# A change to a kernel

A Trainium2 kernel in Tile for eight cores. Each change is traced through the code before it is run; then its result is given, and at the end why.

## The inputs

From the reference program:

~~~python
kernel_name = 'mk_adaln_d1_jaxref_r8_7c9596'
~~~

The reference program's inputs, by name, type and shape, before any split over the cores:

~~~text
L0_attn_x: bfloat16 [4, 1024, 128]
L0_attn_W_q: bfloat16 [128, 128]
L0_attn_W_k: bfloat16 [128, 128]
L0_attn_W_v: bfloat16 [128, 128]
L0_attn_W_o: bfloat16 [128, 128]
L0_attn_gn_weight: bfloat16 [128]
L0_attn_gn_bias: bfloat16 [128]
L0_ffn_router_w: bfloat16 [8, 128]
L0_ffn_router_b: bfloat16 [8]
L0_ffn_w1: bfloat16 [8, 512, 128]
L0_ffn_b1: bfloat16 [8, 512]
L0_ffn_w2: bfloat16 [8, 128, 512]
L0_ffn_b2: bfloat16 [8, 128]
L0_ffn_ln_w: bfloat16 [128]
L0_ffn_ln_b: bfloat16 [128]
L0_c: bfloat16 [4, 128]
L0_wmod: bfloat16 [128, 768]
~~~

## The kernel

This version passes the check below. Parts that the changes do not touch are left out, as marked.

~~~python
import numpy as np
import ml_dtypes
import concourse.bass as bass
import concourse.tile as tile
from concourse import mybir
BF = mybir.dt.bfloat16
F32 = mybir.dt.float32
U32 = mybir.dt.uint32
ALU = mybir.AluOpType
ACT = mybir.ActivationFunctionType
ENG = mybir.EngineType
RG = [list(range(8))]
AX = ("core_a", "core_b", "hbm")
NH, DH, T = 16, 8, 512
def input_shard_spec():
    return {
        "L0_attn_x": (("core_a", "core_b"), "hbm", None),
        "L0_c": (("core_a", "core_b"), None),
        "L0_ffn_w1": (AX, None, None),
        "L0_ffn_w2": (AX, None, None),
    }
def _consts():
    gam = 1.0 - 2.0 ** (-5.0 - np.arange(NH, dtype=np.float64))
    gch = np.repeat(gam, DH)
    p = np.arange(128)
    i = np.arange(T)
    ident = np.eye(128)
    qtab = gch[:, None] ** i[None, :] / np.sqrt(DH)
# ... lines 29 to 31 left out
    bd = (p[:, None] // 8 == p[None, :] // 8).astype(float)
    hm = ((p // 8) % 4)[:, None] == np.arange(4)[None, :]
    iota8 = np.broadcast_to(np.arange(8.0), (128, 8))
    zf = np.eye(128)
    zf[0, :] = -1.0
    zf[:, 0] = 0.0
    sel = np.zeros((128, 8, 128))
    sel[np.arange(8), np.arange(8), 0] = 1.0
    ca = np.concatenate([ident, mask, bd, iota8], 1).astype(ml_dtypes.bfloat16)
    cb = np.concatenate([qtab, vtab.reshape(128, 512)], 1).astype(ml_dtypes.bfloat16)
    bdg = bd * (gch**T)[:, None]
    cf = np.concatenate([bd / 16.0, bdg, hm.astype(float)], 1).astype(np.float32)
    cc = np.concatenate([zf, sel.reshape(128, 1024)], 1).astype(ml_dtypes.bfloat16)
    return ca, cb, cf, cc
def kernel(tc: tile.TileContext, ins: dict, outs: list) -> None:
    with tc.manual_schedule(
        engines={ENG.PE, ENG.DVE, ENG.Activation, ENG.Pool, ENG.SP}
    ):
        _body(tc, ins, outs)
def _body(tc, ins, outs):
    from contextlib import ExitStack
    nc = tc.nc
    x = ins["L0_attn_x"]
    out = outs[0]
    tabs = _consts()
    ca_d, cb_d, cf_d, cz_d = (
        nc.inline_tensor(t, name=f"tabs_{i}") for i, t in enumerate(tabs)
    )
    V, S_, PE, G = nc.vector, nc.scalar, nc.tensor, nc.gpsimd
    XAX = mybir.AxisListType.X
    with ExitStack() as es:
        pool = es.enter_context(tc.sbuf_pool(name="sb", bufs=1))
        work = es.enter_context(tc.sbuf_pool(name="wk", bufs=4))
        ps = es.enter_context(tc.psum_pool(name="ps", bufs=1))
        def sb(shape, dt, name):
            return pool.tile(shape, dt, name=name)
        def bank(b, shape, dt, name):
            return ps.tile(shape, dt, name=name, tag=f"bank{b}", bufs=1)
        w_mine = sb([128, 2, 512], BF, "w_mine")
        w1_all = sb([128, 8, 512], BF, "w1_all")
        w2_all = sb([128, 8, 512], BF, "w2_all")
        sx_mine = sb([128, 8], F32, "sx_mine")
        sx_all = sb([128, 18, 8], F32, "sx_all")
        st_mine = sb([128, 2], F32, "st_mine")
        st_all = sb([128, 8, 2], F32, "st_all")
        o_mine = sb([128, 4, 128], BF, "o_mine")
        o_all = [sb([128, 8, 256], BF, f"o_all{h}") for h in range(2)]
        x_own = sb([128, 4, 128], BF, "x_own")
        w1n = sb([128, 4, 128], BF, "w1n")
        w2n = sb([128, 512], BF, "w2n")
        wn = sb([128, 4, 128], BF, "wn")
        cat = sb([128, 328], BF, "cat")
        cbt = sb([128, 1024], BF, "cbt")
        czt = sb([128, 1152], BF, "czt")
        cft = sb([128, 260], F32, "cft")
        rwn = sb([8, 128], BF, "rwn")
        c_col = sb([128, 1], BF, "c_col")
        gn_col = sb([128, 2], BF, "gn_col")
        wmod = sb([128, 768], BF, "wmod")
        b1n = sb([8, 512], BF, "b1n")
        b1p = sb([128, 4, 512], BF, "b1p")
        b2n = sb([8, 128], BF, "b2n")
        rb = sb([1, 8], BF, "rb")
        lnw = sb([128, 128], BF, "lnw")
        lnb = sb([128, 128], BF, "lnb")
        vz = sb([128, 4, 4, 128], BF, "vz")
        eps5 = sb([128, 1], F32, "eps5")
        eps12 = sb([128, 1], F32, "eps12")
        mhalf = sb([128, 2], F32, "mhalf")
        xn2 = sb([128, 4, 128], BF, "xn2")
        sink = sb([128, 1], F32, "sink")
        def col(ap):
            return ap.rearrange("o c -> c o")
        vpid = V.partition_id()
        pslot = V.snap((vpid & 6) + 9 - (vpid & 1) * 9)
        cc = es.enter_context(
            tc.collective(
                replica_groups=RG,
                shared_outs=[
                    w1_all[:], w2_all[:], sx_all[:, 0:8, :], st_all[:],
                    o_all[0][:], o_all[1][:],
                ],
                sems=6,
            )
        )
        es.enter_context(nc.allow_non_contiguous_dma(reason="columns of 128"))
        sync = nc.sync
        sync.dma_start(out=x_own[:], in_=x[0].rearrange("(p n) c -> p n c", n=4))
# ... lines 120 to 132 stand in the diff
        G.dma_start(out=gn_col[:, 1:2], in_=col(ins["L0_attn_gn_bias"][None, :]))
# ... lines 134 to 152 stand in the diff
        qtab, vtab = cbt[:, 0:512], cbt[:, 512:1024]
        gavg, bdg, hm = cft[:, 0:128], cft[:, 128:256], cft[:, 256:260]
# ... lines 155 to 167 stand in the diff
        sc_rep = sb([128, 2, 128], BF, "sc_rep")
        st1 = sb([128, 4, 6], F32, "st1")
# ... lines 170 to 175 stand in the diff
        V.bn_stats(st1[:, 3, :], x_own[:, 3, :])
        V.tensor_tensor(scf[:], th[:], c_col[:], ALU.mult)
        for n in range(2):
            V.bn_aggr(mv1[:, n, :], st1[:, n, :])
        V.tensor_copy(sc[:, 0:1], scf[:])
# ... lines 181 to 224 stand in the diff
            V.tensor_scalar(
                xn[:, n, :], x_own[:, n, :], mv1[:, n, 0:1], rs1[:, n : n + 1],
# ... lines 227 to 258 stand in the diff
            return bass.AP(
                tensor=zv.tensor, offset=zv.offset, ap=[list(zv.ap[0])] + mr + [[1, 8]]
            )
        for t in range(4):
            V.tensor_tensor(
                vz_view(t, 0, 128, "mr"),
                v_ps[:, t, :].rearrange("p (r m e) -> p m r e", r=4, m=4),
                vtab[:, t * 128 : (t + 1) * 128].rearrange(
                    "p (r m e) -> p m r e", r=4, m=4
# ... lines 268 to 273 stand in the diff
        def scores(tp, r, b):
            sp = bank(b, [128, 512], F32, f"sc{tp}{r}")
            sc_ps[tp, r] = sp
            return sp
        def score_mm(tp, rs):
            for w in range(2):
                for r in rs:
                    for s in range(2):
                        c = 4 * tp + 2 * w + s
                        PE.matmul(
                            sc_ps[tp, r][64 * s : 64 * s + 64, w * 256 : w * 256 + 256],
                            lhsT=kT[32 * r : 32 * r + 32, c * 64 : c * 64 + 64],
                            rhs=qm[32 * r : 32 * r + 32, c, :, :],
                            start=True, stop=True,
                        )
        def score_copy(tp, r):
            S_.copy(Ar[:, 4 * tp + r, :], sc_ps[tp, r][:])
        def score_mask(tp, r, direct=False):
            src = sc_ps[tp, r][:] if direct else Ar[:, 4 * tp + r, :]
            V.tensor_tensor(
                A[r][:, 2 * tp : 2 * tp + 2].rearrange("p w m i -> p (w m) i"),
                src.rearrange("p (w i) -> p w i", i=64),
                mask[:, None, :].to_broadcast([128, 8, 64]),
                ALU.mult,
            )
# ... lines 299 to 307 stand in the diff
                sts[c // 4][:, c % 4, :], lhsT=ktok[0:p1, t, :],
                rhs=vz_view(t, 0, p1, "rm"), start=start, stop=True,
                skip_group_check=True,
            )
        def states(c):
            for t in range(c // 2):
                st_mm(c, t, 128, c == 4 and t == 0)
            if c % 2:
# ... lines 316 to 322 stand in the diff
        )
        inc_x = cc.remote_dma_broadcast_einops(
# ... lines 325 to 364 stand in the diff
                yt, u = y[t // 2, s], t % 2
                c = 2 * t + s
                cs = slice(c * 64, c * 64 + 64)
                if c > 0:
                    PE.matmul(
                        yt[:, u, :], lhsT=S[:, c, :], rhs=qT[:, cs],
                        start=(u == 0), stop=False, skip_group_check=True,
                    )
                for m in range(4):
                    for r in range(4):
                        PE.matmul(
                            yt[32 * r : 32 * r + 32, u, :],
                            lhsT=vz[64 * s : 64 * s + 64, t, m, 32 * r : 32 * r + 32],
# ... lines 378 to 396 stand in the diff
            values(2 * a + 1)
            for s in range(2):
                PE.matmul(
                    y[a, s][:], lhsT=Sp[:], rhs=qv[:, a, s], start=False, stop=True,
                    skip_group_check=True,
                )
# ... lines 403 to 408 stand in the diff
            ALU.mult, ALU.add,
        )
# ... lines 411 to 480 stand in the diff
                rhs=st_all[:, bass.ds(pbase + k, 1), :].rearrange("p o f -> p (o f)"),
                start=(k == 0), stop=(k == 1),
            )
        gm = sb([128, 1], F32, "gm")
        nv = sb([128, 1], F32, "nv")
        rsg = sb([128, 1], F32, "rsg")
        V.tensor_copy(gm[:], gs[:, 0:1])
        V.scalar_tensor_tensor(nv[:], gm[:], gm[:], gs[:, 1:2], ALU.mult, ALU.subtract)
        S_.activation(rsg[:], nv[:], ACT.Sqrt, bias=eps5[:], scale=-1.0)
# ... lines 490 to 496 stand in the diff
                start=True, stop=False, skip_group_check=True,
            )
            PE.matmul(
# ... lines 500 to 516 stand in the diff
        h2T = sb([128, 4, 128], BF, "h2T")
        x2b = sb([128, 4, 128], F32, "x2b")
        def ln2_stats(h):
            hs = slice(2 * h, 2 * h + 2)
            for n in (2 * h, 2 * h + 1):
                V.bn_stats(st3[:, n, :], x2[h][:, n % 2, :])
            for n in (2 * h, 2 * h + 1):
                V.bn_aggr(mv3[:, n, :], st3[:, n, :])
            S_.activation(rs3[:, hs], mv3[:, hs, 1], ACT.Sqrt, bias=eps5[:])
# ... lines 526 to 532 stand in the diff
                    rs3[:, n : n + 1], ALU.subtract, ALU.mult,
                )
                PE.transpose(x2t[:, n % 2, :], xn2[:, n, :], ident)
            S_.copy(x2b[:, hs, :], x2[h][:])
            V.tensor_copy(h2T[:, hs, :], x2t[:])
# ... lines 538 to 553 stand in the diff
                        u[:, j, :], lhsT=wf[:, e, f * 128 : (f + 1) * 128],
                        rhs=h2T[:, 2 * h : 2 * h + 2, :], start=True, stop=True,
                    )
                S_.activation(g[:, 2 * k : 2 * k + 2, :], u[:], ACT.Gelu)
            return g
        vb = {}
# ... lines 560 to 566 stand in the diff
                        v[:], lhsT=g[:, f, w * 128 : (w + 1) * 128],
                        rhs=w2_all[:, e, f * 128 : (f + 1) * 128],
                        start=(f == 0), stop=(f == 3),
                    )
        def combine(i):
            h, e = order[i]
            for w in range(2):
                n = 2 * h + w
                if e == 0:
                    V.tensor_scalar(
                        acc[:, n, :], vb[i, w][:], cw[:, n, 0:1], None, ALU.mult
                    )
                else:
                    V.scalar_tensor_tensor(
                        acc[:, n, :], vb[i, w][:], cw[:, n, e : e + 1], acc[:, n, :],
                        ALU.mult, ALU.add,
                    )
        gs_ = [layer1(0)]
        ln2_apply(1)
# ... lines 586 to 592 stand in the diff
            )
        gs_.append(layer1(1))
# ... lines 595 to 608 stand in the diff
        for k in range(2):
            V.tensor_tensor(
# ... lines 611 to 636 stand in the diff
                    i_ps[:, w, :], lhsT=h2T[:, n, :], rhs=rrf[:, 0:128],
                    start=True, stop=False,
                )
                PE.matmul(
                    i_ps[:, w, :], lhsT=cwT[:, n * 128 : (n + 1) * 128], rhs=b2n[:],
# ... lines 642 to 647 stand in the diff
        z = sb([128, 4, 128], F32, "z")
        def finish_half(h):
            hs = slice(2 * h, 2 * h + 2)
            for n in (2 * h, 2 * h + 1):
                V.bn_stats(st4[:, n, :], acc[:, n, :])
            for n in (2 * h, 2 * h + 1):
                V.bn_aggr(mv4[:, n, :], st4[:, n, :])
            if h == 0:
                G.tensor_scalar(rs4[:, hs], mv4[:, hs, 1], 1e-12, None, ALU.add)
                G.tensor_tensor(rs4[:, hs], rs4[:, hs], mhalf[:], ALU.pow)
            else:
                S_.activation(rs4[:, hs], mv4[:, hs, 1], ACT.Sqrt, bias=eps12[:])
            for n in (2 * h, 2 * h + 1):
                V.scalar_tensor_tensor(
                    z[:, n, :], acc[:, n, :], mv4[:, n, 0:1], lwg[:],
                    ALU.subtract, ALU.mult,
                )
            if h == 1:
                V.reciprocal(rs4[:, hs], rs4[:, hs])
        def send_half(h):
            hs = slice(2 * h, 2 * h + 2)
            for n in (2 * h, 2 * h + 1):
                V.scalar_tensor_tensor(
                    o_mine[:, n, :], z[:, n, :], rs4[:, n : n + 1], x2b[:, n, :],
                    ALU.mult, ALU.add,
                )
            return cc.remote_dma_broadcast_einops(
                o_all[h][:], o_mine[:, hs, :].rearrange("p n c -> p (n c)"),
                remote_sem=cc.sems[4 + h], repeat="R p f -> S p R f",
            )
        def store_half(h, inc):
            cc.wait_inc(cc.sems[4 + h], inc, acquire=[o_all[h][:]])
            dst = out[:, :, :].flatten().rearrange(
                "(r p h f) -> p r h f", r=8, p=128, h=2
            )
            sync.dma_start(out=dst[:, :, h, :], in_=o_all[h][:])
# ... lines 684 to 703 stand in the diff
        store_half(1, inc1)
~~~

## The check

Each version is built for the chip and then run in the instruction-level simulator with its race detector on. The run must end, and the outputs must be finite and agree with the reference within bounds. A version can fail by a data race, a semaphore race, a deadlock, NaN or inf, wrong values, a read of memory that it has not written, or a refusal by the build. The simulator fills memory that was never written with NaN and refuses most reads of bytes that still belong to an earlier tile. Tile gives a tile its slot at its first write; tiles of one tag take their slots in the order in which the code first writes them, while other ready work may be reordered; a deadlock over slots is found when the kernel is built. The race detector takes semaphore waits and drains, with what follows from them, as order. Queue order serves between TensorE's matmuls and transposes, except in the row-tile case below; on another engine it does not order a compute instruction's write after an earlier compute instruction's read, whatever the distance. It also counts as data races, when nothing orders them, two engines on one PSUM bank and 32-partition quadrant, reads included; two matmuls from different row tiles of one tiling mode into one bank and quadrant; and two Pool instructions in which different Q7 cores both read or both write the same 16 partitions, the cores being counted from each operand's start partition. A wait on an engine's compute instruction covers its earlier compute instructions. Most reads of SBUF or PSUM bytes last written under another tensor's name are refused, padding included.

## Change 1, to the kernel above

~~~diff
--- before.py
+++ after.py
@@ -120,13 +120,13 @@
         nc.scalar.dma_start(out=c_col[:], in_=col(ins["L0_c"][:, :]))
         sync.dma_start(out=cat[:], in_=ca_d[:, :])
         sync.dma_start(out=wmod[:], in_=ins["L0_wmod"][:, :])
+        sync.dma_start(out=wn[:, 2, :], in_=ins["L0_attn_W_v"][:, :])
+        sync.dma_start(out=wn[:, 1, :], in_=ins["L0_attn_W_k"][:, :])
         sync.dma_start(out=wn[:, 0, :], in_=ins["L0_attn_W_q"][:, :])
         sync.dma_start(
-            out=w1n[:], in_=ins["L0_ffn_w1"][0].rearrange("(f p) h -> p f h", f=4)
-        )
-        sync.dma_start(out=wn[:, 2, :], in_=ins["L0_attn_W_v"][:, :])
-        sync.dma_start(out=w2n[:], in_=ins["L0_ffn_w2"][0])
-        G.dma_start(out=wn[:, 1, :], in_=ins["L0_attn_W_k"][:, :])
+            out=w1n[:], in_=ins["L0_ffn_w1"][0].rearrange("(p f) h -> p f h", f=4)
+        )
+        G.dma_start(out=w2n[:], in_=ins["L0_ffn_w2"][0])
         G.dma_start(out=wn[:, 3, :], in_=ins["L0_attn_W_o"][:, :])
         G.dma_start(out=rwn[:], in_=ins["L0_ffn_router_w"][:, :])
         G.dma_start(out=gn_col[:, 0:1], in_=col(ins["L0_attn_gn_weight"][None, :]))
@@ -134,19 +134,18 @@
         sync.dma_start(out=cbt[:], in_=cb_d[:, :])
         sync.dma_start(out=cft[:], in_=cf_d[:, :])
         sync.dma_start(out=czt[:], in_=cz_d[:, :])
-        G.memset(b1p[:], 0.0)
         sync.dma_start(out=b1n[:], in_=ins["L0_ffn_b1"][:, :])
         sync.dma_start(
-            out=b1p[0:1, :, :],
-            in_=ins["L0_ffn_b1"].rearrange("(e two) f -> two e f", two=2)[0:1, :, :],
+            out=lnw[:], in_=ins["L0_ffn_ln_w"][None, :].broadcast_to([128, 128])
+        )
+        sync.dma_start(
+            out=lnb[:], in_=ins["L0_ffn_ln_b"][None, :].broadcast_to([128, 128])
         )
         sync.dma_start(out=b2n[:], in_=ins["L0_ffn_b2"][:, :])
         sync.dma_start(out=rb[:], in_=ins["L0_ffn_router_b"][None, :])
+        G.memset(b1p[:], 0.0)
         sync.dma_start(
-            out=lnw[:], in_=ins["L0_ffn_ln_w"][None, :].broadcast_to([128, 128])
-        )
-        sync.dma_start(
-            out=lnb[:], in_=ins["L0_ffn_ln_b"][None, :].broadcast_to([128, 128])
+            out=b1p[0:1, :, :], in_=ins["L0_ffn_b1"][None, 4:8, :]
         )
         ident, mask = cat[:, 0:128], cat[:, 128:192]
         bd, iota8 = cat[:, 192:320], cat[:, 320:328]
@@ -155,13 +154,18 @@
         zf = czt[:, 0:128]
         def sel(e, k=8):
             return czt[0:k, 128 + 128 * e : 256 + 128 * e]
+        wz = sb([128, 512], BF, "wz")
+        V.memset(wz[:], 0.0)
+        V.memset(eps5[:], 1e-5)
+        V.memset(sink[:], 0.0)
         V.memset(vz[:], 0.0)
         V.memset(sx_all[:, 8:18, :], 0.0)
-        V.memset(eps5[:], 1e-5)
         V.memset(eps12[:], 1e-12)
         V.memset(mhalf[:], -0.5)
         V.memset(xn2[:, :, 0:1], 1.0)
-        V.memset(sink[:], 0.0)
+        warm = bank(6, [128, 512], F32, "warm")
+        for _ in range(6):
+            PE.matmul(warm[:], lhsT=wz[:, 0:128], rhs=wz[:], start=True, stop=True)
         th = sb([128, 1], F32, "th")
         scf = sb([128, 1], F32, "scf")
         sc = sb([128, 2], BF, "sc")
@@ -170,6 +174,7 @@
         mv1 = sb([128, 4, 2], F32, "mv1")
         rs1 = sb([128, 4], F32, "rs1")
         S_.activation(th[:], c_col[:], ACT.Tanh, scale=0.5)
+        S_.activation(sink[:], sink[:], ACT.Sqrt)
         for n in range(3):
             V.bn_stats(st1[:, n, :], x_own[:, n, :])
         V.tensor_scalar(th[:], th[:], 0.5, 0.5, ALU.mult, ALU.add)
@@ -181,44 +186,27 @@
         for n in range(2, 4):
             V.bn_aggr(mv1[:, n, :], st1[:, n, :])
         V.tensor_tensor(sc[:, 1:2], scf[:], sc[:, 0:1], ALU.subtract)
+        S_.activation(rs1[:], mv1[:, :, 1], ACT.Sqrt, bias=eps5[:])
         G.tensor_copy(sc_rep[:], sc[:, :, None].to_broadcast([128, 2, 128]))
         mod_ps = bank(1, [128, 4], F32, "mod_ps")
         modc = sb([128, 4], F32, "modc")
         sa, ca1, sbm, cb1 = (modc[:, k : k + 1] for k in range(4))
-        wt_ps = bank(0, [128, 512], BF, "wt_ps")
+        wt_ps = bank(0, [128, 384], BF, "wt_ps")
         w1_ps = bank(2, [128, 512], BF, "w1_ps")
-        w2_ps = bank(3, [128, 512], BF, "w2_ps")
         wT = sb([128, 384], BF, "wT")
-        def wt(k):
-            PE.transpose(wt_ps[:, k * 128 : (k + 1) * 128], wn[:, k, :], ident)
         def mod_col(n, k):
             for j in range(2):
                 PE.matmul(
                     mod_ps[:, n : n + 1], lhsT=wmod[:, k * 128 : (k + 1) * 128],
                     rhs=sc[:, j : j + 1], start=(j == 0), stop=(j == 1),
                 )
-        wt(0)
-        for f in range(4):
-            PE.transpose(w1_ps[:, f * 128 : (f + 1) * 128], w1n[:, f, :], ident)
-        wt(2)
-        wt(1)
         for n, k in enumerate((0, 1, 3, 4)):
             mod_col(n, k)
-        for f in range(4):
-            PE.transpose(
-                w2_ps[:, f * 128 : (f + 1) * 128], w2n[:, f * 128 : (f + 1) * 128], ident
-            )
+        for k in (2, 1, 0):
+            PE.transpose(wt_ps[:, k * 128 : (k + 1) * 128], wn[:, k, :], ident)
         xn = sb([128, 4, 128], BF, "xn")
         hT = sb([128, 512], BF, "hT")
         hTv = hT[:].rearrange("c (p n) -> c n p", n=4)
-        S_.copy(w_mine[:, 0, :], w1_ps[:])
-        inc_w1 = cc.remote_dma_broadcast_einops(
-            w1_all[:], w_mine[:, 0, :], remote_sem=cc.sems[0], repeat="R p f -> S p R f"
-        )
-        S_.activation(rs1[:], mv1[:, :, 1], ACT.Sqrt, bias=eps5[:])
-        S_.copy(wT[:], wt_ps[:, 0:384])
-        V.tensor_copy(modc[:], mod_ps[:])
-        V.tensor_scalar(modc[:, 1:4:2], modc[:, 1:4:2], 1.0, None, ALU.add)
         V.reciprocal(rs1[:], rs1[:])
         xt = [bank(4 + h, [128, 2, 128], BF, f"xt{h}") for h in range(2)]
         for n in range(4):
@@ -227,32 +215,58 @@
                 ALU.subtract, ALU.mult,
             )
             PE.transpose(xt[n // 2][:, n % 2, :], xn[:, n, :], ident)
+            if n == 0:
+                V.tensor_copy(modc[:], mod_ps[:])
+            if n == 1:
+                V.tensor_scalar(modc[:, 1:4:2], modc[:, 1:4:2], 1.0, None, ALU.add)
+        S_.copy(wT[:], wt_ps[:])
         S_.activation(hTv[:, 0:2, :], xt[0][:], ACT.Identity, bias=sa, scale=ca1)
         V.tensor_scalar(hTv[:, 2:4, :], xt[1][:], ca1, sa, ALU.mult, ALU.add)
-        S_.copy(w_mine[:, 1, :], w2_ps[:])
+        for f in range(4):
+            PE.transpose(w1_ps[:, f * 128 : (f + 1) * 128], w1n[:, f, :], ident)
+        S_.copy(w_mine[:, 0, :], w1_ps[:])
+        inc_w1 = cc.remote_dma_broadcast_einops(
+            w1_all[:], w_mine[:, 0, :], remote_sem=cc.sems[0], repeat="R p f -> S p R f"
+        )
         q_ps = bank(0, [128, 512], F32, "q_ps")
         kT_ps = bank(4, [128, 512], F32, "kT_ps")
         v_ps = bank(6, [128, 4, 128], F32, "v_ps")
         k_ps = bank(7, [128, 4, 128], F32, "k_ps")
-        PE.matmul(q_ps[:], lhsT=wT[:, 0:128], rhs=hT[:], start=True, stop=True)
-        PE.matmul(kT_ps[:], lhsT=wT[:, 128:256], rhs=hT[:], start=True, stop=True)
         for dst, o in ((v_ps, 256), (k_ps, 128)):
             for t in range(4):
                 PE.matmul(
                     dst[:, t, :], lhsT=hT[:, t * 128 : (t + 1) * 128],
                     rhs=wT[:, o : o + 128], start=True, stop=True,
                 )
+        PE.matmul(q_ps[:], lhsT=wT[:, 0:128], rhs=hT[:], start=True, stop=True)
+        PE.matmul(kT_ps[:], lhsT=wT[:, 128:256], rhs=hT[:], start=True, stop=True)
+        g_ps = bank(1, [128, 256], F32, "g_ps")
+        for n, k in enumerate((2, 5)):
+            for j in range(2):
+                PE.matmul(
+                    g_ps[:, n * 128 : (n + 1) * 128], lhsT=sc_rep[:, j, :],
+                    rhs=wmod[:, k * 128 : (k + 1) * 128], start=(j == 0), stop=(j == 1),
+                )
+        o_ps = bank(5, [128, 136], BF, "o_ps")
+        PE.transpose(o_ps[:, 0:128], wn[:, 3, :], ident)
+        PE.transpose(o_ps[:, 128:136], rwn[:], ident[0:8, 0:8])
+        w2_ps = bank(3, [128, 512], BF, "w2_ps")
+        for f in range(4):
+            PE.transpose(w2_ps[:, f * 128 : (f + 1) * 128], w2n[:, f::4], ident)
         qT = sb([128, 512], BF, "qT")
         kT = sb([128, 512], BF, "kT")
         ktok = sb([128, 4, 128], BF, "ktok")
+        gsb = sb([128, 256], F32, "gsb")
+        owr = sb([128, 136], BF, "owr")
+        M = sb([128, 128], BF, "M")
         qm = sb([128, 8, 4, 64], BF, "qm")
         qTv = qT[:].rearrange("p (c i) -> p c i", i=64)
-        V.tensor_tensor(qT[:], q_ps[:], qtab, ALU.mult)
+        S_.copy(ktok[:], k_ps[:])
+        S_.copy(gsb[:], g_ps[:])
         S_.copy(kT[:], kT_ps[:])
-        for m in range(3):
-            V.tensor_scalar(qm[:, :, m, :], qTv, hm[:, m : m + 1], None, ALU.mult)
+        S_.copy(owr[:], o_ps[:])
         S_.mul(qm[:, :, 3, :], qTv, hm[:, 3:4])
-        S_.copy(ktok[:], k_ps[:])
+        S_.copy(w_mine[:, 1, :], w2_ps[:])
         def vz_view(t, p0, p1, order):
             zv = vz[p0:p1, t, :, :].rearrange("p m f -> p (m f)")
             mr = [[136, 4], [32, 4]] if order == "mr" else [[32, 4], [136, 4]]
@@ -268,6 +282,20 @@
                 ),
                 ALU.mult,
             )
+        V.tensor_tensor(qT[:], q_ps[:], qtab, ALU.mult)
+        for m in range(3):
+            V.tensor_scalar(qm[:, :, m, :], qTv, hm[:, m : m + 1], None, ALU.mult)
+        gab = sb([128, 256], F32, "gab")
+        gsg = sb([128, 256], F32, "gsg")
+        ga, gb = gab[:, 0:128], gab[:, 128:256]
+        wo = sb([128, 128], BF, "wo")
+        wog = sb([128, 128], BF, "wog")
+        gnf = sb([128, 2], F32, "gnf")
+        gnb_rep = sb([128, 128], BF, "gnb_rep")
+        G.tensor_copy(gnf[:], gn_col[:])
+        G.tensor_copy(gnb_rep[:], gn_col[:, 1:2].to_broadcast([128, 128]))
+        G.tensor_scalar(gsg[:], gsb[:], 0.25, -0.25, ALU.max, ALU.add)
+        G.tensor_scalar(gab[:], gsb[:], -0.25, None, ALU.min)
         A = [sb([128, 4, 4, 64], BF, f"a{r}") for r in range(4)]
         Ar = sb([128, 8, 512], BF, "Ar")
         sc_ps = {}
@@ -299,9 +327,6 @@
         S = sb([128, 8, 128], BF, "S")
         Sr = sb([128, 8, 128], BF, "Sr")
         stm = sb([128, 128], F32, "stm")
-        for r, b in zip(range(4), (2, 3, 5, 1)):
-            scores(0, r, b)
-        score_mm(0, range(4))
         sts = [bank(6, [128, 4, 128], F32, "stA"), bank(7, [128, 4, 128], F32, "stB")]
         def st_mm(c, t, p1, start):
             PE.matmul(
@@ -316,7 +341,8 @@
                 st_mm(c, c // 2, 64, False)
         for t in range(4):
             st_mm(0, t, 128, t == 0)
-        score_mask(0, 0, direct=True)
+        for c in range(1, 4):
+            states(c)
         V.tensor_tensor(stm[:], sts[0][:, 0, :], bdg, ALU.mult)
         V.tensor_reduce(
             sx_mine[:], stm[:].rearrange("p (h e) -> p e h", e=8), XAX, ALU.add
@@ -325,40 +351,79 @@
             sx_all[:, 0:8, :], sx_mine[:], remote_sem=cc.sems[1],
             repeat="R p f -> S p R f",
         )
+        G.tensor_tensor(gab[:], gab[:], gsg[:], ALU.add)
+        G.tensor_scalar(gsg[:], gsb[:], 0.0, 0.5, ALU.is_ge, ALU.mult)
+        G.tensor_tensor(gab[:], gab[:], gsg[:], ALU.add)
+        G.tensor_tensor(wo[:], owr[:, 0:128], ga, ALU.mult)
+        G.tensor_scalar(wog[:], wo[:], gnf[:, 0:1], None, ALU.mult)
         inc_w2 = cc.remote_dma_broadcast_einops(
             w2_all[:], w_mine[:, 1, :], remote_sem=cc.sems[2], repeat="R p f -> S p R f"
         )
+        for r, b in zip(range(4), (2, 1, 5, 3)):
+            scores(0, r, b)
+        score_mm(0, (0, 1, 2, 3))
+        S_.copy(Sr[:, 1:4, :], sts[0][:, 1:4, :])
+        score_mask(0, 0, direct=True)
         for r in range(1, 4):
             score_copy(0, r)
+        for c in range(4, 8):
+            states(c)
         scores(1, 0, 0)
         scores(1, 1, 4)
-        for c in range(1, 4):
-            states(c)
         score_mm(1, (0, 1))
-        for c in range(4, 8):
-            states(c)
         scores(1, 2, 2)
-        scores(1, 3, 3)
+        scores(1, 3, 1)
         score_mm(1, (2, 3))
-        S_.copy(Sr[:, 1:4, :], sts[0][:, 1:4, :])
         score_copy(1, 0)
-        score_copy(1, 1)
         S_.copy(Sr[:, 4:8, :], sts[1][:])
-        score_copy(1, 2)
         for r in range(1, 4):
-            score_mask(0, r)
+            score_copy(1, r)
+        score_mask(0, 1)
         V.tensor_tensor(
             S[:, 1:4, :], Sr[:, 1:4, :], bd[:, None, :].to_broadcast([128, 3, 128]),
             ALU.mult,
         )
+        score_mask(0, 2)
+        score_mask(0, 3)
+        Sp = sb([128, 128], BF, "Sp")
         score_mask(1, 0)
-        score_mask(1, 1)
+        cc.wait_inc(cc.sems[1], inc_x, acquire=[sx_all[:, 0:8, :]])
+        V.tensor_tensor(
+            Sp[:].rearrange("p (h e) -> p h e", e=8),
+            bd.rearrange("p (h e) -> p h e", e=8),
+            sx_all[:, bass.ds(pslot, 1), :].to_broadcast([128, 16, 8]),
+            ALU.mult,
+        )
         V.tensor_tensor(
             S[:, 4:8, :], Sr[:, 4:8, :], bd[:, None, :].to_broadcast([128, 4, 128]),
             ALU.mult,
         )
-        score_mask(1, 3, direct=True)
-        score_mask(1, 2)
+        for r in range(1, 4):
+            score_mask(1, r)
+        S_.mul(M[:], zf, cb1)
+        S_.copy(M[:, 0:1], sbm)
+        wf = sb([128, 8, 512], BF, "wf")
+        fb = {}
+        def fold_mm(e, b):
+            u = bank(b, [128, 512], F32, f"fold{e}")
+            fb[e] = u
+            PE.matmul(u[:], lhsT=M[:], rhs=w1_all[:, e, :], start=True, stop=e >= 4)
+            if e < 4:
+                PE.matmul(
+                    u[:].rearrange("p (f q) -> p f q", f=4), lhsT=sel(e),
+                    rhs=b1n[:].rearrange("e (q f) -> e f q", f=4),
+                    start=False, stop=True,
+                )
+        def fold_out(e):
+            if e < 4:
+                S_.copy(wf[:, e, :], fb[e][:])
+            else:
+                V.tensor_tensor(
+                    wf[:, e, :].rearrange("p (f q) -> p f q", f=4),
+                    fb[e][:].rearrange("p (f q) -> p f q", f=4),
+                    b1p[:, e - 4, :].rearrange("p (q f) -> p f q", f=4),
+                    ALU.add,
+                )
         y = {}
         def values(t):
             for s in range(2):
@@ -378,19 +443,11 @@
                             rhs=A[r][64 * s : 64 * s + 64, t, m, :],
                             start=(c == 0 and m == 0), stop=False, skip_group_check=True,
                         )
-        Sp = sb([128, 128], BF, "Sp")
-        cc.wait_inc(cc.sems[1], inc_x, acquire=[sx_all[:, 0:8, :]])
-        V.tensor_tensor(
-            Sp[:].rearrange("p (h e) -> p h e", e=8),
-            bd.rearrange("p (h e) -> p h e", e=8),
-            sx_all[:, bass.ds(pslot, 1), :].to_broadcast([128, 16, 8]),
-            ALU.mult,
-        )
         qv = qT[:].rearrange("p (a t s i) -> p a s t i", a=2, s=2, i=64)
         st2 = sb([128, 4, 6], F32, "st2")
         yT = sb([128, 512], BF, "yT")
         yTv = yT[:].rearrange("p (a t s i) -> p a s t i", a=2, s=2, i=64)
-        for a, bs in enumerate(((5, 1), (6, 7))):
+        for a, bs in enumerate(((5, 3), (6, 7))):
             for s in range(2):
                 y[a, s] = bank(bs[s], [128, 2, 64], F32, f"y{a}{s}")
             values(2 * a)
@@ -403,6 +460,12 @@
             for s in range(2):
                 V.bn_stats(st2[:, 2 * a + s, :], y[a, s][:].rearrange("p t i -> p (t i)"))
                 S_.copy(yTv[:, a, s], y[a, s][:])
+            if a == 0:
+                cc.wait_inc(cc.sems[0], inc_w1, acquire=[w1_all[:]])
+                fold_mm(0, 0)
+                fold_mm(1, 4)
+                tpid = PE.partition_id()
+                pbase = PE.snap(tpid & 6)
         V.bn_aggr(st_mine[:], st2[:].rearrange("p s f -> p (s f)"))
         V.scalar_tensor_tensor(
             st_mine[:, 1:2], st_mine[:, 0:1], st_mine[:, 0:1], st_mine[:, 1:2],
@@ -411,70 +474,16 @@
         inc_s = cc.remote_dma_broadcast_einops(
             st_all[:], st_mine[:], remote_sem=cc.sems[3], repeat="R p f -> S p R f"
         )
-        tpid = PE.partition_id()
-        pbase = PE.snap(tpid & 6)
-        M = sb([128, 128], BF, "M")
-        S_.mul(M[:], zf, cb1)
-        S_.copy(M[:, 0:1], sbm)
-        wf = sb([128, 8, 512], BF, "wf")
-        fb = {}
-        cc.wait_inc(cc.sems[0], inc_w1, acquire=[w1_all[:]])
-        def fold_mm(e, b):
-            u = bank(b, [128, 512], F32, f"fold{e}")
-            fb[e] = u
-            PE.matmul(u[:], lhsT=M[:], rhs=w1_all[:, e, :], start=True, stop=e % 2 == 0)
-            if e % 2:
-                PE.matmul(u[:], lhsT=sel(e), rhs=b1n[:], start=False, stop=True)
-        def fold_out(e):
-            if e % 2:
-                S_.copy(wf[:, e, :], fb[e][:])
-            else:
-                V.tensor_tensor(wf[:, e, :], fb[e][:], b1p[:, e // 2, :], ALU.add)
-        g_ps = bank(5, [128, 256], F32, "g_ps")
-        for n, k in enumerate((2, 5)):
-            for j in range(2):
-                PE.matmul(
-                    g_ps[:, n * 128 : (n + 1) * 128], lhsT=sc_rep[:, j, :],
-                    rhs=wmod[:, k * 128 : (k + 1) * 128], start=(j == 0), stop=(j == 1),
-                )
-        o_ps = bank(1, [128, 136], BF, "o_ps")
-        PE.transpose(o_ps[:, 0:128], wn[:, 3, :], ident)
-        PE.transpose(o_ps[:, 128:136], rwn[:], ident[0:8, 0:8])
-        gab = sb([128, 256], F32, "gab")
-        gsg = sb([128, 256], F32, "gsg")
-        V.tensor_scalar(gsg[:], g_ps[:], 0.0, 2.0, ALU.is_ge, ALU.mult)
-        V.tensor_scalar(gab[:], g_ps[:], -1.0, 0.25, ALU.mult, ALU.max)
-        V.tensor_tensor(gab[:], gab[:], g_ps[:], ALU.max)
-        V.scalar_tensor_tensor(gab[:], gsg[:], -1.0, gab[:], ALU.add, ALU.mult)
-        ga, gb = gab[:, 0:128], gab[:, 128:256]
-        wo = sb([128, 128], BF, "wo")
-        wog = sb([128, 128], BF, "wog")
-        gnf = sb([128, 2], F32, "gnf")
-        gnb_rep = sb([128, 128], BF, "gnb_rep")
-        rwT = sb([128, 8], BF, "rwT")
-        V.tensor_tensor(wo[:], o_ps[:, 0:128], ga, ALU.mult)
-        S_.copy(rwT[:], o_ps[:, 128:136])
-        G.tensor_copy(gnf[:], gn_col[:])
-        G.tensor_copy(gnb_rep[:], gn_col[:, 1:2].to_broadcast([128, 128]))
-        G.tensor_scalar(wog[:], wo[:], gnf[:, 0:1], None, ALU.mult)
+        fold_out(0)
+        fold_out(1)
         lwg = sb([128, 128], F32, "lwg")
         lbg = sb([128, 128], F32, "lbg")
         G.tensor_tensor(lwg[:], lnw[:], gb, ALU.mult)
         G.tensor_tensor(lbg[:], lnb[:], gb, ALU.mult)
-        rr_ps = bank(7, [128, 136], F32, "rr_ps")
-        PE.matmul(rr_ps[:, 0:128], lhsT=M[:], rhs=ident, start=True, stop=True)
-        PE.matmul(rr_ps[:, 128:136], lhsT=M[:], rhs=rwT[:], start=True, stop=False)
-        PE.matmul(rr_ps[:, 128:136], lhsT=sel(0, 1), rhs=rb[:], start=False, stop=True)
-        rrf = sb([128, 136], BF, "rrf")
-        S_.copy(rrf[:], rr_ps[:])
-        for e, b in ((0, 2), (1, 3), (2, 0), (3, 4)):
-            fold_mm(e, b)
-        fold_out(0)
-        fold_out(1)
+        fold_mm(2, 2)
         fold_out(2)
-        fold_out(3)
         cc.wait_inc(cc.sems[3], inc_s, acquire=[st_all[:]])
-        gs = bank(1, [128, 2], F32, "gs")
+        gs = bank(5, [128, 2], F32, "gs")
         for k in range(2):
             PE.matmul(
                 gs[:], lhsT=gavg,
@@ -490,7 +499,7 @@
         V.reciprocal(rsg[:], rsg[:])
         ynT = sb([128, 512], BF, "ynT")
         V.tensor_scalar(ynT[:], yT[:], gm[:], rsg[:], ALU.subtract, ALU.mult)
-        x2 = [bank(6 - h, [128, 2, 128], F32, f"x2_{h}") for h in range(2)]
+        x2 = [bank(6 + h, [128, 2, 128], F32, f"x2_{h}") for h in range(2)]
         for h in range(2):
             PE.matmul(
                 x2[h][:], lhsT=ident, rhs=x_own[:, 2 * h : 2 * h + 2, :],
@@ -500,17 +509,18 @@
                 x2[h][:], lhsT=gnb_rep[:], rhs=wo[:, None, :].to_broadcast([128, 2, 128]),
                 start=False, stop=False, skip_group_check=True,
             )
-        fold_mm(4, 2)
-        fold_mm(5, 3)
+        rr_ps = bank(3, [128, 136], F32, "rr_ps")
+        PE.matmul(rr_ps[:, 0:128], lhsT=M[:], rhs=ident, start=True, stop=True)
+        PE.matmul(rr_ps[:, 128:136], lhsT=M[:], rhs=owr[:, 128:136], start=True, stop=False)
+        PE.matmul(rr_ps[:, 128:136], lhsT=sel(0, 1), rhs=rb[:], start=False, stop=True)
         for n in range(4):
             PE.matmul(
                 x2[n // 2][:, n % 2, :], lhsT=ynT[:, n::4], rhs=wog[:],
                 start=False, stop=True, skip_group_check=True,
             )
-        fold_mm(6, 0)
-        fold_mm(7, 4)
-        fold_out(4)
-        fold_out(5)
+        rrf = sb([128, 136], BF, "rrf")
+        S_.copy(rrf[:], rr_ps[:])
+        fold_mm(3, 1)
         st3 = sb([128, 4, 6], F32, "st3")
         mv3 = sb([128, 4, 2], F32, "mv3")
         rs3 = sb([128, 4], F32, "rs3")
@@ -526,7 +536,7 @@
         def ln2_apply(h):
             hs = slice(2 * h, 2 * h + 2)
             V.reciprocal(rs3[:, hs], rs3[:, hs])
-            x2t = bank((1, 7)[h], [128, 2, 128], BF, f"x2t{h}")
+            x2t = bank((5, 3)[h], [128, 2, 128], BF, f"x2t{h}")
             for n in (2 * h, 2 * h + 1):
                 V.tensor_scalar(
                     xn2[:, n, 1:128], x2[h][:, n % 2, 1:128], mv3[:, n, 0:1],
@@ -538,16 +548,19 @@
         ln2_stats(0)
         ln2_stats(1)
         S_.activation(sink[:], sink[:], ACT.Gelu)
+        fold_out(3)
         ln2_apply(0)
         acc = sb([128, 4, 128], F32, "acc")
         cw = sb([128, 4, 8], F32, "cw")
-        ubanks = [(2, 3), (5, 6), (0, 4)]
+        ring = (0, 4, 2, 1, 6)
+        vbank = (5, 7)
+        MISC = 3
         order = [(h, e) for h in range(2) for e in range(8)]
         def layer1(i):
             h, e = order[i]
             g = work.tile([128, 4, 256], BF, name="g", tag="g")
             for k in range(2):
-                u = bank(ubanks[i % 3][k], [128, 2, 256], F32, f"u{h}_{e}_{k}")
+                u = bank(ring[(2 * i + k) % 5], [128, 2, 256], F32, f"u{h}_{e}_{k}")
                 for j in range(2):
                     f = 2 * k + j
                     PE.matmul(
@@ -560,7 +573,7 @@
         def layer2(i, g):
             h, e = order[i]
             for w in range(2):
-                v = bank((1, 7)[w], [128, 128], F32, f"v{h}_{e}_{w}")
+                v = bank(vbank[w], [128, 128], F32, f"v{h}_{e}_{w}")
                 vb[i, w] = v
                 for f in range(4):
                     PE.matmul(
@@ -586,7 +599,7 @@
         G.tensor_tensor(
             x2b[:], x2b[:], lbg[:, None, :].to_broadcast([128, 4, 128]), ALU.add
         )
-        lg = bank(1, [128, 4, 8], F32, "lg")
+        lg = bank(MISC, [128, 4, 8], F32, "lg")
         for n in range(4):
             PE.matmul(
                 lg[:, n, :], lhsT=h2T[:, n, :], rhs=rrf[:, 128:136], start=True, stop=True
@@ -595,14 +608,15 @@
         top = sb([128, 4, 8], F32, "top")
         tix = sb([128, 4, 8], U32, "tix")
         tif = sb([128, 4, 2], F32, "tif")
-        dl = sb([128, 4], F32, "dl")
-        wtop = sb([128, 4, 2], F32, "wtop")
+        dl = sb([128, 4, 1], F32, "dl")
         eq = sb([128, 2, 4, 8], F32, "eq")
+        em = sb([128, 4, 8], F32, "em")
+        ed = sb([128, 4, 8], F32, "ed")
         cwb = sb([128, 4, 8], BF, "cwb")
         for n in range(4):
             V.max(top[:, n, :], lg[:, n, :])
-        V.tensor_tensor(dl[:], top[:, :, 0], top[:, :, 1], ALU.subtract)
-        S_.activation(wtop[:, :, 0], dl[:], ACT.Tanh, scale=0.5)
+        V.tensor_tensor(dl[:], top[:, :, 0:1], top[:, :, 1:2], ALU.subtract)
+        S_.activation(dl[:], dl[:], ACT.Tanh, scale=0.5)
         for n in range(4):
             V.max_index(tix[:, n, :], top[:, n, :], lg[:, n, :])
         V.tensor_copy(tif[:], tix[:, :, 0:2])
@@ -611,26 +625,21 @@
                 eq[:, k, :, :], iota8[:, None, :].to_broadcast([128, 4, 8]),
                 tif[:, :, k : k + 1].to_broadcast([128, 4, 8]), ALU.is_equal,
             )
-        V.tensor_scalar(wtop[:, :, 1], wtop[:, :, 0], -0.5, 0.5, ALU.mult, ALU.add)
-        V.tensor_scalar(wtop[:, :, 0], wtop[:, :, 0], 0.5, 0.5, ALU.mult, ALU.add)
-        for k in range(2):
-            V.tensor_tensor(
-                eq[:, k, :, :], eq[:, k, :, :],
-                wtop[:, :, k : k + 1].to_broadcast([128, 4, 8]), ALU.mult,
-            )
-        V.tensor_tensor(cw[:], eq[:, 0], eq[:, 1], ALU.add)
+        V.tensor_tensor(ed[:], eq[:, 0], eq[:, 1], ALU.subtract)
+        V.tensor_tensor(em[:], eq[:, 0], eq[:, 1], ALU.add)
+        V.tensor_scalar(em[:], em[:], 0.5, None, ALU.mult)
+        V.tensor_tensor(ed[:], ed[:], dl[:].to_broadcast([128, 4, 8]), ALU.mult)
+        V.scalar_tensor_tensor(cw[:], ed[:], 0.5, em[:], ALU.mult, ALU.add)
         V.tensor_copy(cwb[:], cw[:])
-        fold_out(6)
-        fold_out(7)
-        gs_.append(layer1(2))
         cc.wait_inc(cc.sems[2], inc_w2, acquire=[w2_all[:]])
         cwT = sb([8, 512], BF, "cwT")
-        cwT_ps = bank(7, [8, 512], BF, "cwT_ps")
-        for n in range(4):
-            PE.transpose(cwT_ps[:, n * 128 : (n + 1) * 128], cwb[:, n, :], ident)
-        V.tensor_copy(cwT[:], cwT_ps[:])
+        def cw_transpose():
+            cwT_ps = bank(MISC, [8, 512], BF, "cwT_ps")
+            for n in range(4):
+                PE.transpose(cwT_ps[:, n * 128 : (n + 1) * 128], cwb[:, n, :], ident)
+            V.tensor_copy(cwT[:], cwT_ps[:])
         def residual(h):
-            i_ps = bank(1, [128, 2, 128], F32, f"i_ps{h}")
+            i_ps = bank(MISC, [128, 2, 128], F32, f"i_ps{h}")
             for w in range(2):
                 n = 2 * h + w
                 PE.matmul(
@@ -642,6 +651,11 @@
                     start=False, stop=True,
                 )
             return i_ps
+        def add_residual(h, i_ps):
+            V.tensor_tensor(
+                acc[:, 2 * h : 2 * h + 2, :], acc[:, 2 * h : 2 * h + 2, :], i_ps[:],
+                ALU.add,
+            )
         st4 = sb([128, 4, 6], F32, "st4")
         mv4 = sb([128, 4, 2], F32, "mv4")
         rs4 = sb([128, 4], F32, "rs4")
@@ -684,20 +698,23 @@
         inc0 = None
         for i in range(16):
             h, e = order[i]
-            if (h, e) in ((0, 2), (1, 2)):
+            layer2(i, gs_[i])
+            if i < 4:
+                fold_mm(4 + i, MISC)
+                fold_out(4 + i)
+            if i == 4:
+                cw_transpose()
+            if i in (6, 9):
                 i_ps = residual(h)
-                V.tensor_tensor(
-                    acc[:, 2 * h : 2 * h + 2, :], acc[:, 2 * h : 2 * h + 2, :], i_ps[:],
-                    ALU.add,
-                )
-            layer2(i, gs_[i])
             combine(i)
+            if i in (6, 9):
+                add_residual(h, i_ps)
             if i == 7:
                 finish_half(0)
             if i == 9:
                 inc0 = send_half(0)
-            if i + 3 < 16:
-                gs_.append(layer1(i + 3))
+            if i + 2 < 16:
+                gs_.append(layer1(i + 2))
         finish_half(1)
         inc1 = send_half(1)
         store_half(0, inc0)
~~~

### Trace

1. The diff, hunk by hunk.
 - Loads: reordered. `w1n` changes to "(p f) h -> p f h", `w2n` moves to the Pool queue, and `b1p[0:1]` takes `L0_ffn_b1[None, 4:8, :]`.
 - Setup: new `wz`, memsets reordered, six warm matmuls into bank 6, and an early Sqrt on `sink`.
 - Projection: `wt_ps` narrows to 384 columns, w1 transposes come later, w2 transposes go to bank 3 with `w2n[:, f::4]`, and `g_ps` (bank 1) and `o_ps` (bank 5) come earlier. `gsb` and `owr` are new. `qT`, `kT`, `ktok`, `qm` evacuations are reordered.
 - Gates: `gab`, `gsg`, `wo` move to Pool.
 - Scores and states: reordered. Score banks are (2,1,5,3), then 0, 4, 2, 1.
 - Folds: `e >= 4` uses `b1p`, the others use `sel(e)`. Folds 4 to 7 go through bank 3.
 - Values: `y` banks (5,3) and (6,7). `gs` is in 5, `x2` in 6 and 7, `rr_ps` in 3.
 - Experts: ring (0,4,2,1,6), vbank (5,7), MISC 3, lookahead two. Combine weights are rewritten.

2. Does the new w1 row order agree with w2 and the biases? With "(p f)", `w1n[p, f]` is hidden row 4p+f, so column f*128+p of `w1_ps` is hidden unit 4p+f. `w2n[:, f::4]` takes columns 4p+f, and its transpose puts unit 4p+f on partition p in block f. For f=0, p=1 both give unit 4; for f=3, p=127 both give 511. The bias rhs "e (q f) -> e f q" gives b1[4q+f] at (f, q), and `fold_out` reads `b1p` in the same order. All four agree.

3. Does `b1p` match its use? Rows 4 to 7 land at slots 0 to 3 of partition 0; `fold_out` uses slot `e - 4`, so e=4 reads slot 0 and e=7 slot 3. The `G.memset(b1p[:], 0.0)` precedes the DMA in code, so the overlap is tracked as a write after a write. For e=0..3 `sel(e)` supplies the bias in partition 0, with `stop=e >= 4` leaving the group open for it. Consistent.

4. Warm matmuls: `V.memset(wz[:], 0.0)` writes both operands first. `warm` fills one bank of 512 fp32 and is never read; `v_ps` is next in bank 6, on the same engine. Nothing stale is consumed.

5. Evacuations after the projections, operand by operand. `k_ps`, `g_ps`, `kT_ps`, `o_ps` and `w2_ps` are written by PE in the lines above their `S_.copy` readers. The line between them is `S_.mul(qm[:, :, 3, :], qTv, hm[:, 3:4])`. Who writes `qT` before it? `qT` is created by `qT = sb([128, 512], BF, "qT")` in the same block, and `qTv` is a view of it. The old code had `V.tensor_tensor(qT[:], q_ps[:], qtab, ALU.mult)` directly after `qTv`, ahead of the mul. The diff deletes that line there.

6. Following the deletion: the new text reads `S_.copy(ktok...)`, `S_.copy(gsb...)`, `S_.copy(kT...)`, `S_.copy(owr...)`, `S_.mul(qm[:, :, 3, :], qTv, ...)`, `S_.copy(w_mine[:, 1, :]...)`, then `vz_view`, then the four vz products. Only after those comes `+        V.tensor_tensor(qT[:], q_ps[:], qtab, ALU.mult)`. So the mul is traced before the first write of `qT`.

7. Can dependency tracking put the write first anyway? Dependencies come from the access history in the order the code issues instructions. At the mul that history holds no write of `qT`, so there is no read-after-write edge. The later Vector write is instead a write after this read, which would hold it behind the mul. Could an earlier line fill the bytes? The pool has `bufs=1` and the name `qT` is created once; no memset touches it, since the printed memsets cover `wz`, `eps5`, `sink`, `vz`, `sx_all`, `eps12`, `mhalf`, `xn2`, `b1p`. A tile also has no slot until its first write. The ScalarE read covers all 512 columns of `qT`, none of them written.

8. Does it matter downstream? `qm[:, c, 3, :]` is the fourth of the head-masked copies and is part of `rhs=qm[32 * r : 32 * r + 32, c, :, :]` in every score matmul. A read that got through would carry NaN into the scores. The first event is still the read of unwritten bytes.

9. Gate algebra on Pool: `gsg` = max(g, 0.25) - 0.25, `gab` = min(g, -0.25), sum, then plus 0.5 times (g >= 0). For g=1: 0.75 - 0.25 + 0.5 = 1. For g=0.1: 0 - 0.25 + 0.5 = 0.25. For g=-1: 0 - 1 + 0 = -1. The old clamp gives 1, 0.25, -1. All operands are SBUF (`gsb`, `owr`), so the rule that GpSimd cannot reach PSUM, stated on the Trainium skill's PSUM page, is kept.

10. Bank reuse, briefly. Bank 3: `w2_ps`, score (0,3), `y` (0,1), `rr_ps`, `x2t1`, `lg`, fold 4. Each earlier tile's printed reader stands in code before the next tile's first write. Bank 1: `mod_ps`, `g_ps`, scores (0,1) and (1,3), fold 3, ring, likewise. At i=0 of the ring, u uses banks 0 and 4; i=2 uses 6 and 0; `x2_0` in bank 6 is read by `ln2_apply(0)` and the `x2b` copy before that. No slot cycle appears.

11. Combine weights: with t = tanh(d/2), `cw` = 0.5*t*(eq0 - eq1) + 0.5*(eq0 + eq1), which is 0.5+0.5t for the top expert and 0.5-0.5t for the second, as before.

12. Weighing: layout, gates, bias and banks hold. The `qT` read is ahead of its only producer in code order, on every schedule. It should be met as a read of never-written memory, ahead of any NaN in the result; a refusal at build for an unplaced tile is the nearest alternative.

Verdict before the run: it reads memory that it has not written, or goes out of bounds (chance of passing: 3 in 100).

### Result

The version read memory that it had not written, or went out of bounds.

~~~text
concourse.bass_interp.WorkerFailure: Worker process crashed during simulation: 1 (exit code 1), 2 (exit code 1), 3 (exit code 1), 4 (exit code 1), 5 (exit code 1), 6 (exit code 1), 7 (exit code 1), 8 (exit code 1)
Worker 1 raised RuntimeError: Attempt to read data for sbuf tensor qT_273 (id: 52) accessed memory that's uninitialized
(The other workers' errors are in this exception's `raised`, and on stderr.)
~~~

## Trying a fix

Steps 5 to 7 found this fault: Worker 1's uninitialized sbuf tensor `qT_273` (id 52) is `qT`, read by the early `S_.mul`. The mul must follow the write of `qT`; moving the mul, rather than that write, keeps the new order in which the vz products come first.

~~~diff
--- before.py
+++ after.py
@@ -266,5 +266,4 @@
         S_.copy(kT[:], kT_ps[:])
         S_.copy(owr[:], o_ps[:])
-        S_.mul(qm[:, :, 3, :], qTv, hm[:, 3:4])
         S_.copy(w_mine[:, 1, :], w2_ps[:])
         def vz_view(t, p0, p1, order):
@@ -284,4 +283,5 @@
             )
         V.tensor_tensor(qT[:], q_ps[:], qtab, ALU.mult)
+        S_.mul(qm[:, :, 3, :], qTv, hm[:, 3:4])
         for m in range(3):
             V.tensor_scalar(qm[:, :, m, :], qTv, hm[:, m : m + 1], None, ALU.mult)
~~~

The mul now has a read-after-write edge on the full Vector write of `qT`, and it still precedes every `score_mm`. On ScalarE only the `w_mine` copy moves ahead of it, and that copy needs only `w2_ps`. No tile or bank is added, and no cycle arises. The remaining risk is a second fault, in the bank ring, the folds or the Pool arithmetic, that the early stop hid; the printed order there shows none. Chance of passing: 86 in 100.

The patched version passed the check.

The run confirms the cause and the order of the moved mul; the patched version was not run on a chip. The patch cures the fault: the mul now waits for the Vector write of `qT`, the true dependency. It gives up no part of the change. Placing the `qT` multiply ahead of the vz products and of the mul is another place to mend, at the cost of the new vz-first order. The hunks passed together; none was tested alone.

## Why change 1 failed

Tile derives dependencies from the access history in the order in which the code issues instructions, views included, so a read gets a wait only on a write that already stands above it. Before the change, the Vector multiply into `qT` stood ahead of the mul and supplied the read-after-write wait.

A chip would be harmed too: by the code, every score matmul takes `qm[32 * r : 32 * r + 32, c, :, :]`, whose fourth masked copy would come from whatever the SBUF bytes held. Not run on a chip.

The trace in hindsight. The verdict before the run was right. Steps 5 to 7 decided it and hold. The recounted values hold as well: units 1\*4+0=4 and 127\*4+3=511 in step 2, and the gate values 1, 0.25 and -1 in step 9. The message settles the doubt left in step 12 between a read of unwritten memory and a build refusal: the program was built and the simulator stopped. The pass of the patched version shows that the layout, gate, bank and weight changes, which it keeps, together satisfy the check. Step 8's NaN in the scores was not reached by a run.

To carry over. When instructions are reordered under Tile, on one engine or across several, check for each read that moved or that a moved write feeds, views included, that the writes whose values it needs still stand earlier in code order.
